# A change to a kernel

A Trainium2 kernel in raw Bass. Each change is traced through the code before it is run; then its result is given, and at the end why.

## The kernel

This version passes the check below. Parts that the changes do not touch are left out, as marked.

~~~python
from contextlib import ExitStack
import concourse.bass as bass
import numpy as np
from concourse import mybir
P = 128
F32 = mybir.dt.float32
U32 = mybir.dt.uint32
I32 = mybir.dt.int32
ALU = mybir.AluOpType
ACT = mybir.ActivationFunctionType
AX = mybir.AxisListType.X
EPS = 1e-5
class Signal:
    def __init__(self, sem, per, unit=1):
        self.sem, self.per, self.unit = sem, per, unit
    def at(self, b, k=None):
        k = self.per - 1 if k is None else k
        return (b * self.per + (k + 1)) * self.unit
def wait(eng, sig, b, k=None):
    if isinstance(b, int) and b < 0:
        return
    eng.wait_ge(sig.sem, sig.at(b, k))
def decoder_layer(nc, x, ctx_in, w_qkv, w_out, wq, bq, wk, bk, wv, bv, wo, bo, router_w, w1, b1, w2, b2, out):
    B, S, D = x.shape
    K2 = ctx_in.shape[1]
    E, _, F = w1.shape
    H = 16
    DH = D // H
    SEG = 128
    NSEG = S // SEG
    KEYS = SEG // 2
    KC = D // P
    FC = F // P
    HH = H // KC
    RT = 2
    RROWS, RH = P // RT, HH // RT
    NT = B * S // P
    TPB = S // P
    NTILE = NT + E - 1
    LIST = B * S
    LIST_ROWS = E * LIST + (E - 1) * P
    RW = 64
    SCALE = float(DH) ** -0.5
    CH = -(-HH * K2 // P)
    LASTROWS = HH * K2 - (CH - 1) * P
# ... lines 46 to 50 left out
    with ExitStack() as top:
        def alloc(stack, name, shape, dt=F32):
            return stack.enter_context(nc.sbuf_tensor(name, shape, dt))
        def psum(name, shape):
            return top.enter_context(nc.psum_tensor(name, shape, F32))
        def signal(name, per, unit=1):
            return Signal(top.enter_context(nc.semaphore(name)), per, unit)
        ps_s = psum("ps_s", [P, 2, 512])
        ps_t = psum("ps_t", [P, 2, 512])
        ps_m = psum("ps_m", [P, 3, 512])
# ... lines 61 to 73 left out
        before = alloc(top, "before", [P, RW])
# ... lines 75 to 100 left out
        with ExitStack() as part1:
            def sb1(name, shape, dt=F32):
                return alloc(part1, name, shape, dt)
# ... lines 104 to 113 left out
            xres = sb1("xres", [P, TPB, D])
            xT = sb1("xT", [P, KC, S])
            xkT = sb1("xkT", [P, KC, NSEG, KEYS])
            qT = sb1("qT", [P, KC, S])
# ... lines 118 to 145 left out
            x2s = sb1("x2s", [P, TPB, D])
            x2T = sb1("x2T", [P, KC, S])
        fill = x2T[:].rearrange("p c s -> p (c s)")
        assert LIST_ROWS % P == 0
        w_raw = [qxT, oTx, x1r, x2s]
        XR = 6
        SLOTS_AHEAD, ROWS_AHEAD = 4, 3
        with ExitStack() as part2:
            def sb2(name, shape, dt=F32):
                return alloc(part2, name, shape, dt)
# ... lines 156 to 169 left out
        lists = nc.dram_tensor("token_lists", (LIST_ROWS, 2), F32, kind="Internal").ap()
        x2_dram = nc.dram_tensor("x2_rows", (B * S, D), F32, kind="Internal").ap()
# ... lines 172 to 186 left out
        V_PIECES = [(c, h, max(h * K2, c * P) - c * P, max(h * K2, c * P) - h * K2,
                     min((h + 1) * K2, (c + 1) * P) - max(h * K2, c * P))
                    for h in range(HH) for c in range(CH) if max(h * K2, c * P) < min((h + 1) * K2, (c + 1) * P)]
        vx_placed = [signal(f"vx_placed{n}", len(V_PIECES), 16) for n in range(2)]
        x2_stored = [signal(f"x2_stored{t}", 1, 16) for t in range(TPB)]
        UN = {"a": 2, "x": 4}
        sc_done = {u: signal(f"sc_done_{u}", n) for u, n in UN.items()}
        pT_done = {u: signal(f"pT_done_{u}", n) for u, n in UN.items()}
        pv_done = {u: signal(f"pv_done_{u}", n) for u, n in UN.items()}
        max_done = {u: signal(f"max_done_{u}", n) for u, n in UN.items()}
        sub_done = {u: signal(f"sub_done_{u}", n) for u, n in UN.items()}
# ... lines 198 to 203 left out
        JN = {"xT": 2, "q": 2, "k": 1, "v": 2, "oa": 2, "x1T": 2, "ctxT": 1, "kx": 1, "qx": 2, "vx": 1, "ox": 2,
              "x2T": 2, "rt": 1, "rk": 1}
        computed = {j: signal(f"computed_{j}", n) for j, n in JN.items()}
        taken = {j: signal(f"taken_{j}", n) for j, n in JN.items()}
# ... lines 208 to 215 left out
        STAGES = ("max", "less_max", "is_max", "weigh", "first", "count", "onehot", "count_tile", "gate_sum", "gate",
                  "pick", "place")
        routed = signal("routed", len(STAGES))
# ... lines 219 to 221 left out
        part1_signals = [routed, gate_exp_done, token_stepped, x_loaded, xres_loaded,
                         ctx_loaded, *x2_stored, kblk_made, kxblk_made, x1r_made]
        for group in (sc_done, pT_done, pv_done, max_done, sub_done, exp_done, sum_done, rec_done, pT_copied,
                      scaled, o_taken, computed, taken, stats_done, mean_done, eps_added, rstd_done, ln_done):
            part1_signals += group.values()
        dve2 = signal("dve2", 1)
        fill_made = signal("fill_made", 1)
        lists_filled = signal("lists_filled", 2, 16)
        total_done = signal("total_done", 1)
        rows_cleared = signal("rows_cleared", 1)
        plan_made = signal("plan_made", 2)
        plan_spread = signal("plan_spread", 1)
        plan_ready = signal("plan_ready", 1)
        f_names = ("xgT_done", "xgT_copied", "h_done", "w1_copied_act", "w1_copied_dve",
                   "gelu_done", "y_done",
                   "bias_added", "res_done", "st3_done", "mv3_done", "ve3_done", "rs3_done", "ln3_done")
        f = {n: signal(n, 1) for n in f_names}
        gathered = [signal(f"gathered{m}", 1, 16) for m in range(XR)]
        b2_loaded = [signal(f"b2_loaded{m}", 1, 16) for m in range(XR)]
        slots_loaded = [signal(f"slots_loaded{m}", 1, 16) for m in range(XR)]
        stored = [signal(f"stored{m}", 1, 16) for m in range(XR)]
        def wait_ring(eng, ring, g, m, behind=0):
            wait(eng, ring[(m - behind) % XR], g + (m - behind) // XR)
        def exists(b):
            return not isinstance(b, int) or 0 <= b < B
        MB = 3
        JOBS = [
            [("ctxT", 0, 2), ("kx", 0, 2), ("ox", 0, 3), ("vx", 0, 2), ("x1T", 1, 2)],
            [("qx", 0, 2), ("qx", 1, 2)],
            [("x2T", 0, 3), ("ox", 1, 3)],
            [("oa", 0, 1), ("xT", 0, 0), ("xT", 1, 0)],
            [("k", 0, 0), ("rk", 0, 4), ("oa", 1, 1), ("v", 0, 0), ("q", 0, 0), ("q", 1, 0)],
            [("x2T", 1, 3), ("v", 1, 0), ("x1T", 0, 1), ("rt", 0, 3)],
        ]
        PE_ORDER = [
            ("job", "scores", "attend", "probT", "job"),
            ("scores", "attend", "probT"),
            ("attend", "probT", "scores"),
            ("attend", "scores", "probT"),
            ("attend", "probT", "scores", "job"),
            ("attend", "probT", "scores", "job"),
        ]
        ACT_ORDER = [
            ("job", "take_o", "probT", "job", "exp", "job"),
            ("take_o", "gate_exp", "probT", "job", "job", "exp", "job", "job"),
            ("probT", "take_o", "exp", "job", "job", "job"),
            ("take_o", "probT", "job", "job", "job", "exp", "job"),
            ("take_o", "probT", "job", "job", "exp", "job", "job"),
            ("probT", "take_o", "job", "job", "exp", "job", "job"),
        ]
        DVE_ORDER = [
            ("sum", "route", "reciprocal", "max", "route", "route", "less_max", "layernorm11", "job", "stats20", "mean20"),
            ("sum", "route", "reciprocal", "max", "route", "less_max", "layernorm20", "job"),
            ("sum", "route", "reciprocal", "max", "route", "less_max", "job", "job", "stats21", "mean21"),
            ("sum", "route", "reciprocal", "max", "route", "less_max", "job", "job", "stats10", "mean10"),
            ("sum", "reciprocal", "layernorm10", "max", "route", "less_max", "job", "job", "job", "stats11", "mean11"),
            ("layernorm21", "sum", "route", "reciprocal", "max", "route", "less_max"),
        ]
        POOL_ORDER = [
            ("rstd11", "scale"),
            ("rstd20", "scale", "kxblk"),
            ("scale",),
            ("scale", "x1r"),
            ("rstd10", "rstd21", "scale"),
            ("kblk", "scale", "enter"),
        ]
        FLAT = [j for step in JOBS for j in step]
        UNITS = [("a", 0), ("a", 1), ("x", 0), ("x", 1), ("x", 2), ("x", 3)]
        LAG = {"a": 1, "x": 2}
        LAST_LAG = 4
        RING_HELD = set()
        def job_before(g):
            for back in range(MB, 4 * len(FLAT), MB):
                it, m = divmod(g - back, len(FLAT))
                if exists(it - FLAT[m][2]):
                    return FLAT[m][0], FLAT[m][1], it - FLAT[m][2]
            return None
        def unit_at(n, i):
            it = i + n // 6
            kind, k = UNITS[n % 6]
            return kind, k, it - LAG[kind], (n % 6) % 2
        def unit_before(n, i, by):
            for back in range(by, 24, by):
                u = unit_at(n - back, i)
                if exists(u[2]):
                    return u[:3]
            return None
        def wait_for(eng, signals, event):
            if event is not None:
                wait(eng, signals[event[0]], event[2], event[1])
        def bank_of(n):
            return ps_m[:, n % MB, 0:256]
        def norm_of(what):
            return int(what[-2]), int(what[-1])
        def norm_batch(which, s, i):
            return i - (3 if which == 2 else 1 if s >= 3 else 2)
        def step_of(order, step, i, mine=lambda job: True):
            start = sum(len(s) for s in JOBS[:step])
            jobs = [(i * len(FLAT) + n, job, k, lag) for n, (job, k, lag) in enumerate(JOBS[step], start) if mine(job)]
            places = list(order) + ["job"] * (len(jobs) - order.count("job"))
            for what in places:
                if what != "job":
                    yield what, None
                elif jobs:
                    n, job, k, lag = jobs.pop(0)
                    if exists(i - lag):
                        yield what, (n, job, k, i - lag)
        block = top.enter_context(nc.Block())
        out_rows = out.rearrange("b s d -> (b s) d")
        def tail_of_part1(eng):
            for sig in part1_signals:
                eng.wait_ge(sig.sem, sig.at(B - 1))
            for sig in vx_placed:
                eng.wait_ge(sig.sem, sig.at(B // 2 - 1))
        N_LOADS = 7
        def for_tiles(eng, one, extra):
            for j in range(NTILE + extra):
                one(j, j // XR, j % XR)
        def w1_copy(eng, copy, c, name, j, m):
            e = eng.value_load(e_i[0:1, j:j + 1], min_val=0, max_val=E - 1)
            wait(eng, f["h_done"], j - 2)
            copy(w1b[:, m % 2, c, :], w1s[:, bass.ds(e, 1), c, :].rearrange("p a f -> p (a f)")).then_inc(
                f[name].sem, 1)
        def every_batch(eng, iteration):
            for i in range(B + LAST_LAG):
                iteration(eng, i)
        def settled(eng):
            eng.sem_inc(carried.sem, 1)
        def sp_iteration(sp, i):
            p, a, c, z = i, i - 1, i - 2, i - 3
            if exists(a):
                wait(sp, taken["oa"], a - 1, 1)
                sp.dma_start(xres[:], x_tiles(a)).then_inc(xres_loaded.sem, 16)
                wait(sp, computed["ctxT"], a - 1)
                sp.dma_start(ctx_s[0:K2, :], row_of(ctx_in, a)).then_inc(ctx_loaded.sem, 16)
            if exists(c):
                if c == 0:
                    sp.wait_ge(dve2.sem, 1)
                sp.wait_ge(taken["vx"].sem, taken["vx"].at(c))
                wait(sp, pv_done["x"], c - 2)
                vrows = vrow[:].rearrange("p (h g d) -> p h g d", h=KC, d=DH)
                for ch, h, row, key, n in V_PIECES:
                    at = (h - 2 * G0[ch]) * DH
                    sp.dma_start(vX[row:row + n, c % 2, ch, :, at:at + DH], vrows[key:key + n, :, h, :]).then_inc(
                        vx_placed[c % 2].sem, 16)
            if exists(z):
                sp.wait_ge(ln_done[2].sem, ln_done[2].at(z, 0))
                sp.dma_start(x2_tile(z, 0), x2s[:, 0, :]).then_inc(x2_stored[0].sem, 16)
                sp.wait_ge(ln_done[2].sem, ln_done[2].at(z, 1))
                sp.dma_start(x2_tile(z, 1), x2s[:, 1, :]).then_inc(x2_stored[1].sem, 16)
            if not isinstance(i, int) or i < B - 1:
                sp.wait_ge(computed["xT"].sem, computed["xT"].at(p))
                sp.dma_start(xs[:], x_tiles(p + 1)).then_inc(x_loaded.sem, 16)
        def row_of(t, b):
            if isinstance(b, int):
                return t[b]
            return t[bass.ds(b, 1)].rearrange("a s d -> (a s) d")
        def x_tiles(b):
            return row_of(x, b).rearrange("(t p) d -> p t d", p=P)
        def x2_tile(b, t):
            v = x2_dram.rearrange("(b t p) d -> b t p d", t=TPB, p=P)
            if isinstance(b, int):
                return v[b, t]
            return v[bass.ds(b, 1), t].rearrange("a p d -> (a p) d")
        def load_experts(sp, e):
            if isinstance(e, int):
                d1, d2, s1, s2 = w1s[:, e], w2s[:, e], w1[e], w2[e]
            else:
                d1 = w1s[:, bass.ds(e, 1)].rearrange("p a c f -> p (a c) f")
                d2 = w2s[:, bass.ds(e, 1)].rearrange("p a c f -> p (a c) f")
                s1 = w1[bass.ds(e, 1)].rearrange("a d f -> (a d) f")
                s2 = w2[bass.ds(e, 1)].rearrange("a d f -> (a d) f")
            sp.dma_start(d1, s1.rearrange("(c p) f -> p c f", p=P)).then_inc(experts_loaded.sem, 16)
            sp.dma_start(d2, s2.rearrange("(c p) d -> p c d", p=P)).then_inc(experts_loaded.sem, 16)
        @block.sync
        def _(sp):
            def load(dst, src):
                sp.dma_start(dst, src).then_inc(w_loaded.sem, 16)
            sp.dma_start(xs[:], x_tiles(0)).then_inc(x_loaded.sem, 16)
            sp.dma_start(wqkv_s[:], w_qkv.rearrange("(c p) n -> p c n", p=P)).then_inc(qkv_loaded.sem, 16)
            for n, w in enumerate((wq, wk, wv, wo)):
                sp.dma_start(w_raw[n][:], w.rearrange("(c p) d -> p c d", p=P)).then_inc(square_loaded.sem, 16)
            load(wout_s[:], w_out.rearrange("(c p) n -> p c n", p=P))
            load(router_s[:, :, 0:E], router_w.rearrange("(c p) n -> p c n", p=P))
            for dst, src in ((bq_s, bq), (bk_s, bk), (bv_s, bv)):
                with nc.allow_non_contiguous_dma("a bias of 256 values, by partition"):
                    load(dst[:], src.rearrange("(c p) -> p c", p=P))
            load(bo_s[:], bo.rearrange("(a d) -> a d", a=1).to_broadcast([P, D]))
            load(oTa[0:E * FC, 0, 0:P], b1.rearrange("e (c p) -> (e c) p", p=P))
            sp.wait_ge(fill_made.sem, 1)
            flat_lists = lists.rearrange("(p r) c -> p (r c)", p=P)
            half = LIST_ROWS // P // 2 * 2
            sp.dma_start(flat_lists[:, 0:half], fill[:, 0:half]).then_inc(lists_filled.sem, 16)
            sp.dma_start(flat_lists[:, half:], fill[:, 0:2 * (LIST_ROWS // P) - half]).then_inc(lists_filled.sem, 16)
            for i in range(B + LAST_LAG):
                sp_iteration(sp, i)
                if i < E:
                    load_experts(sp, i)
            sp.wait_ge(plan_ready.sem, 1)
            tail_of_part1(sp)
            for sig in entered:
                sp.wait_ge(sig.sem, sig.at(B - 1))
            def slots_load(j, g, m):
                row = sp.value_load(row_i[0:1, j:j + 1], min_val=0, max_val=LIST_ROWS - P)
                wait_ring(sp, slots_loaded, g, m, XR)
                with nc.allow_non_contiguous_dma("a token's number and weight"):
                    sp.dma_start(slots[:, j], lists[bass.ds(row, P), :]).then_inc(slots_loaded[m].sem, 16)
            def one(j, g, m):
                if j + SLOTS_AHEAD < NTILE:
                    slots_load(j + SLOTS_AHEAD, g + (m + SLOTS_AHEAD) // XR, (m + SLOTS_AHEAD) % XR)
                e = sp.value_load(e_i[0:1, j:j + 1], min_val=0, max_val=E - 1)
                wait(sp, f["bias_added"], j - XR)
                src = b2[bass.ds(e, 1), :].to_broadcast([P, D])
                sp.dma_start(b2r[:, m, :], src).then_inc(b2_loaded[m].sem, 16)
# ... lines 436 to 438 left out
        def transpose(dst, src):
            return nc.tensor.transpose(dst, src, ident[:])
        def pe_scores(pe, n, i):
            kind, k, b, par = unit_at(n, i)
            if not exists(b):
                return
            wait_for(pe, sub_done, unit_before(n, i, 1))
            if kind == "a":
                if b == 0:
                    pe.wait_ge(taken["q"].sem, taken["q"].at(b))
                if k == 0:
                    pe.wait_ge(kblk_made.sem, kblk_made.at(b))
                for h in range(KC):
                    for r in range(RT):
                        rows = slice(r * RROWS, (r + 1) * RROWS)
                        last = nc.tensor.matmul(ps_s[:, r, h * RH * KEYS:(h + 1) * RH * KEYS],
                                                qT[rows, h, k * SEG:(k + 1) * SEG],
                                                kblk[rows, h, k].rearrange("p h k -> p (h k)"), start=True, stop=True)
            else:
                if k == 0:
                    pe.wait_ge(taken["qx"].sem, taken["qx"].at(b))
                    pe.wait_ge(kxblk_made.sem, kxblk_made.at(b))
                t, h = k // 2, k % 2
                for r in range(RT):
                    rows = slice(r * RROWS, (r + 1) * RROWS)
                    last = nc.tensor.matmul(ps_s[:, r, 0:RH * K2], qxT[rows, h, t * P:(t + 1) * P],
                                            kxblk[rows, h].rearrange("p h k -> p (h k)"),
                                            start=True, stop=True)
            last.then_inc(sc_done[kind].sem, 1)
        def pe_probT(pe, n, i):
            kind, k, b, par = unit_at(n, i)
            if not exists(b):
                return
            pe.wait_ge(scaled[kind].sem, scaled[kind].at(b, k))
            width = H * KEYS if kind == "a" else HH * K2
            for c in range(-(-width // P)):
                cols = min(P, width - c * P)
                last = transpose(ps_t[0:cols, c // 4, (c % 4) * P:(c % 4) * P + P],
                                 prob[:, n % 3, c * P:c * P + cols])
            last.then_inc(pT_done[kind].sem, 1)
        def pe_attend(pe, n, i):
            kind, k, b, par = unit_at(n, i)
            if not exists(b):
                return
            pe.wait_ge(pT_copied[kind].sem, pT_copied[kind].at(b, k))
            if kind == "a":
                for h in range(KC):
                    for g in range(HH // 2):
                        r, of_row = divmod(g, RH // 2)
                        chunk = (r * KC + h) * (RH // 2) + of_row
                        pair = h * (HH // 2) + g
                        last = nc.tensor.matmul(ps_o[32 * g:32 * g + 32, h * P:(h + 1) * P],
                                                vA[:, k, 32 * pair:32 * pair + 32],
                                                probT[:, par, chunk * P:(chunk + 1) * P], start=True, stop=True)
            else:
                if k == 0:
                    pe.wait_ge(vx_placed[b % 2].sem, vx_placed[b % 2].at(b // 2))
                h = k % 2
                for part in range(2):
                    for g in range(HH // 2):
                        c = 2 * g * K2 // P + part
                        rows = LASTROWS if c == CH - 1 else P
                        off = 32 * (g - G0[c])
                        last = nc.tensor.matmul(ps_o[32 * g:32 * g + 32, 0:P], vX[0:rows, b % 2, c, h, off:off + 32],
                                                probT[0:rows, par, c * P:(c + 1) * P],
                                                start=(part == 0), stop=(part == 1))
            last.then_inc(pv_done[kind].sem, 1)
        def pe_job(pe, n, job, k, b, i):
            dst = bank_of(n)
            if (job, k) not in RING_HELD:
                wait_for(pe, taken, job_before(n))
            def project(lhs, rhs, dst=dst, width=D):
                for c in range(KC):
                    last = nc.tensor.matmul(dst[:, 0:width], lhs(c), rhs(c), start=(c == 0), stop=(c == KC - 1))
                return last
            cols = slice(k * P, (k + 1) * P)
            if job == "xT":
                if k == 0:
                    pe.wait_ge(x_loaded.sem, x_loaded.at(b))
                for c in range(KC):
                    last = transpose(dst[:, c * P:(c + 1) * P], xs[:, k, c * P:(c + 1) * P])
            elif job == "x1T":
                pe.wait_ge(ln_done[1].sem, ln_done[1].at(b, k))
                for c in range(KC):
                    last = transpose(dst[:, c * P:(c + 1) * P], x1[:, k, c * P:(c + 1) * P])
            elif job == "x2T":
                pe.wait_ge(ln_done[2].sem, ln_done[2].at(b, k))
                for c in range(KC):
                    last = transpose(dst[:, c * P:(c + 1) * P], x2s[:, k, c * P:(c + 1) * P])
            elif job == "ctxT":
                pe.wait_ge(ctx_loaded.sem, ctx_loaded.at(b))
                for c in range(KC):
                    last = nc.tensor.transpose(dst[:, c * P:c * P + K2], ctx_s[0:K2, c * P:(c + 1) * P],
                                               ident[0:K2, 0:K2])
            elif job == "q":
                last = project(lambda c: wqkv_s[:, c, cols], lambda c: xT[:, c, :])
            elif job == "k":
                pe.wait_ge(taken["xT"].sem, taken["xT"].at(b))
                for h in range(KC):
                    last = project(lambda c: wqkv_s[:, c, D + h * P:D + (h + 1) * P],
                                   lambda c: xkT[:, c].rearrange("p s k -> p (s k)"), dst[:, h * P:], P)
            elif job == "v":
                for c in range(KC):
                    heads = wqkv_s[:, c, 2 * D:3 * D].rearrange("p (g o d) -> p g o d", o=2, d=DH)
                    for o in range(2):
                        last = nc.tensor.matmul(dst[o * KEYS:(o + 1) * KEYS, 0:P], xkT[:, c, k, :], heads[:, :, o, :],
                                                start=(c == 0), stop=(c == KC - 1))
            elif job == "oa":
                pe.wait_ge(o_taken["a"].sem, o_taken["a"].at(b, k))
                last = project(lambda c: oTa[:, c, cols], lambda c: wout_s[:, c, :])
            elif job == "qx":
                if k == 0:
                    pe.wait_ge(taken["x1T"].sem, taken["x1T"].at(b))
                last = project(lambda c: wT[:, 0, c, cols], lambda c: x1T[:, c, :])
            elif job == "kx":
                pe.wait_ge(taken["ctxT"].sem, taken["ctxT"].at(b))
                for h in range(KC):
                    last = project(lambda c: wT[:, 1, c, h * P:(h + 1) * P],
                                   lambda c: ctxT[:, c, :], dst[:, h * P:], K2)
            elif job == "vx":
                for c in range(KC):
                    last = nc.tensor.matmul(dst[0:K2, 0:D], ctxT[:, c, :], wT[:, 2, c, :], start=(c == 0),
                                            stop=(c == KC - 1))
            elif job == "ox":
                pe.wait_ge(o_taken["x"].sem, o_taken["x"].at(b, 2 * k + 1))
                last = project(lambda c: oTx[:, c, cols], lambda c: wT[:, 3, c, :])
            elif job == "rt":
                pe.wait_ge(taken["x2T"].sem, taken["x2T"].at(b))
                for t in range(TPB):
                    last = project(lambda c: x2T[:, c, t * P:(t + 1) * P], lambda c: router_s[:, c, :],
                                   dst[:, t * RW:], RW)
            elif job == "rk":
                pe.wait_ge(routed.sem, routed.at(b, STAGES.index("count_tile")))
                nc.tensor.matmul(dst[:, 0:RW], tri[:], onehot[:], start=True, stop=False)
                last = nc.tensor.matmul(dst[:, 0:RW], ones[:], before[:], start=False, stop=True)
            last.then_inc(computed[job].sem, 1)
        def pe_weights(pe, s):
            if s == 0:
                pe.wait_ge(square_loaded.sem, square_loaded.at(0))
                pe.wait_ge(w_loaded.sem, 16 * N_LOADS)
                for job in ("xT", "q", "k", "v"):
                    pe.wait_ge(taken[job].sem, taken[job].at(0))
                for n in range(4):
# ... lines 582 to 610 left out
        def _(pe):
# ... lines 612 to 624 left out
            def gathered_rows(j, g, m):
                wait_ring(pe, gathered, g, m)
                for c in range(KC):
                    last = transpose(ps_x[m % 2][:, c * P:(c + 1) * P], xg[:, m, c * P:(c + 1) * P])
                last.then_inc(f["xgT_done"].sem, 1)
            def expert_of(j):
                return pe.value_load(e_i[0:1, j:j + 1], min_val=0, max_val=E - 1)
            def one(j, g, m):
# ... lines 633 to 646 left out
                if 1 <= j <= NTILE:
                    if j == NTILE:
                        wait(pe, f["gelu_done"], j - 1)
                        wait(pe, f["bias_added"], j - 3)
                    for c in range(FC):
                        last = nc.tensor.matmul(ps_m[:, (m - 1) % 2, 0:D], hT[:, (m - 1) % 2, c, :],
                                                w2s[:, bass.ds(e_before, 1), c, :].rearrange("p a f -> p (a f)"),
                                                start=(c == 0), stop=(c == FC - 1))
                    last.then_inc(f["y_done"].sem, 1)
            for _ in range(5):
                nc.tensor.matmul(ps_t[:, 0, :], ident[:], w1s[:, 0, 0, :], start=True, stop=True)
            gathered_rows(0, 0, 0)
            for_tiles(pe, one, 1)
        def act_probT(act, n, i):
            kind, k, b, par = unit_at(n, i)
            if not exists(b):
                return
            act.wait_ge(pT_done[kind].sem, pT_done[kind].at(b, k))
            if kind == "a":
                last = nc.scalar.copy(probT[:, par, :], ps_t[:].rearrange("p b n -> p (b n)"))
            else:
                nc.scalar.copy(probT[:, par, 0:512], ps_t[:, 0, :])
                last = nc.scalar.copy(probT[0:LASTROWS, par, 512:640], ps_t[0:LASTROWS, 1, 0:P])
            last.then_inc(pT_copied[kind].sem, 1)
        def act_take_o(act, n, i):
            kind, k, b, par = unit_at(n, i)
            if not exists(b):
                return
            act.wait_ge(pv_done[kind].sem, pv_done[kind].at(b, k))
            if kind == "a":
                last = nc.scalar.copy(oTa[:, :, k * SEG:(k + 1) * SEG],
                                      ps_o[:, 0:256].rearrange("p (c n) -> p c n", c=KC))
            else:
                t, h = k // 2, k % 2
                last = nc.scalar.copy(oTx[:, h, t * P:(t + 1) * P], ps_o[:, 0:P])
            last.then_inc(o_taken[kind].sem, 1)
        def act_exp(act, n, i):
            kind, k, b, par = unit_at(n, i)
            if not exists(b):
                return
            width = H * KEYS if kind == "a" else HH * K2
            act.wait_ge(sub_done[kind].sem, sub_done[kind].at(b, k))
            nc.scalar.activation(prob[:, n % 3, 0:width], prob[:, n % 3, 0:width], ACT.Exp,
                                 scale=SCALE).then_inc(exp_done[kind].sem, 1)
        def act_take(act, n, job, k, b):
            src = bank_of(n)
            act.wait_ge(computed[job].sem, computed[job].at(b, k))
            pair = src.rearrange("p (c n) -> p c n", c=KC)
            cols = slice(k * P, (k + 1) * P)
            if job == "xT":
                nc.scalar.copy(xT[:, :, cols], pair)
                grid = pair.rearrange("p c (r o k e) -> p c r o k e", o=2, k=8, e=2)
                dst = xkT[:, :, k].rearrange("p c (r o k) -> p c r o k", o=2, k=8)
                for o in range(2):
                    last = nc.scalar.copy(dst[:, :, :, o, :], grid[:, :, :, o, :, o])
            elif job == "q":
                last = nc.scalar.copy(qT[:, k, :], src)
            elif job == "k":
                last = nc.scalar.copy(kT[:].rearrange("p c s k -> p (c s k)"), src)
            elif job == "v":
                if isinstance(b, int) and b == 0:
                    act.wait_ge(dve2.sem, 1)
                dst = vA[:, k, :].rearrange("p (g o d) -> p g o d", o=2, d=DH)
                for o in range(2):
                    rows = slice(o * KEYS, (o + 1) * KEYS)
                    last = nc.scalar.copy(dst[rows, :, o, :], src[rows, 0:P].rearrange("p (g d) -> p g d", d=DH))
            elif job == "x1T":
                last = nc.scalar.copy(x1T[:, :, cols], pair)
            elif job == "ctxT":
                last = nc.scalar.copy(ctxT[:], pair[:, :, 0:K2])
            elif job == "vx":
                wait(act, vx_placed[(b - 1) % 2], (b - 1) // 2)
                last = nc.scalar.copy(vrow[0:K2, :], src[0:K2, :])
            elif job == "kx":
                for c in range(KC):
                    last = nc.scalar.activation(kxT[:, c, :], pair[:, c, 0:K2], ACT.Identity, bias=bk_s[:, c:c + 1])
            elif job == "qx":
                last = nc.scalar.activation(qxT[:, k, :], src, ACT.Identity, bias=bq_s[:, k:k + 1])
            elif job == "x2T":
                last = nc.scalar.copy(x2T[:, :, cols], pair)
            elif job == "rt":
                last = nc.scalar.copy(logits[:], src[:, 0:TPB * RW].rearrange("p (t e) -> p t e", t=TPB)[:, :, 0:E])
            last.then_inc(taken[job].sem, 1)
        BY_DVE = ("oa", "ox", "rk")
        def act_gate_exp(act, b):
            if not exists(b):
                return
            act.wait_ge(routed.sem, routed.at(b, STAGES.index("less_max")))
            nc.scalar.activation(lexp[:].rearrange("p t e -> p (t e)"), ldif[:].rearrange("p t e -> p (t e)"),
                                 ACT.Exp).then_inc(gate_exp_done.sem, 1)
        def act_weights(act, s):
            if s == 0:
                act.wait_ge(squares_done.sem, 1)
                for n in range(4):
                    nc.scalar.copy(wT[:, n].rearrange("p c d -> p (c d)"), w_banks[n])
                nc.scalar.copy(b1t[:], ps_m[:, 1, 0:E * FC]).then_inc(wT_drained.sem, 1)
                act.wait_ge(consts_ready.sem, 1)
                act.wait_ge(lists_filled.sem, lists_filled.at(0))
        def act_iteration(act, i):
            for s in range(6):
                for what, job in step_of(ACT_ORDER[s], s, i, lambda j: j not in BY_DVE):
                    if what == "probT":
                        act_probT(act, s - 2, i)
                    elif what == "take_o":
                        act_take_o(act, s - 3, i)
                    elif what == "exp":
                        act_exp(act, s, i)
                    elif what == "gate_exp":
                        act_gate_exp(act, i - 4)
                    else:
                        act_take(act, *job)
                if isinstance(i, int) and i == 1:
                    act_weights(act, s)
        @block.scalar
        def _(act):
            every_batch(act, act_iteration)
            act.wait_ge(plan_ready.sem, 1)
            tail_of_part1(act)
            def rows_copy(j, m):
                act.wait_ge(f["xgT_done"].sem, f["xgT_done"].at(j))
                nc.scalar.copy(xgT[:, m % 2, :], ps_x[m % 2][:, 0:D]).then_inc(f["xgT_copied"].sem, 1)
            def one(j, g, m):
                if j + 1 < NTILE:
                    w1_copy(act, nc.scalar.copy, 0, "w1_copied_act", j + 1, m + 1)
                if j < NTILE:
                    e = act.value_load(e_i[0:1, j:j + 1], min_val=0, max_val=E - 1)
                    act.wait_ge(f["h_done"].sem, f["h_done"].at(j))
                    for c in range(FC):
                        last = nc.scalar.activation(hT[:, m % 2, c, :], ps_s[:, m % 2, c * P:(c + 1) * P], ACT.Gelu,
                                                    bias=b1t[:, bass.ds(e * FC + c, 1)])
                    last.then_inc(f["gelu_done"].sem, 1)
                if j + 1 < NTILE:
                    rows_copy(j + 1, m + 1)
            act.wait_ge(experts_loaded.sem, 32 * E)
            w1_copy(act, nc.scalar.copy, 0, "w1_copied_act", 0, 0)
            rows_copy(0, 0)
            for_tiles(act, one, 0)
        def unit_views(kind, par, third):
            if kind == "a":
                return (ps_s[:].rearrange("p b (h k) -> p (b h) k", k=KEYS),
                        prob[:, third, :].rearrange("p (h k) -> p h k", k=KEYS), H, mx[:, par, :],
                        mx[:, par, :, None].to_broadcast([P, H, KEYS]))
            return (ps_s[:, :, 0:4 * K2].rearrange("p b (h k) -> p b h k", k=K2),
                    prob[:, third, 0:HH * K2].rearrange("p (b h k) -> p b h k", b=2, k=K2), HH,
                    mx[:, par, 0:HH].rearrange("p (b h) -> p b h", b=2),
                    mx[:, par, 0:HH].rearrange("p (b h) -> p b h", b=2)[:, :, :, None].to_broadcast([P, 2, 4, K2]))
        def dve_max(dve, n, i):
            kind, k, b, par = unit_at(n, i)
            if not exists(b):
                return
            s, p, _, m, mb = unit_views(kind, par, n % 3)
            dve.wait_ge(sc_done[kind].sem, sc_done[kind].at(b, k))
            nc.vector.tensor_reduce(m, s, axis=AX, op=ALU.max).then_inc(max_done[kind].sem, 1)
        def dve_less_max(dve, n, i):
            kind, k, b, par = unit_at(n, i)
            if not exists(b):
                return
            s, p, _, m, mb = unit_views(kind, par, n % 3)
            dve.wait_ge(max_done[kind].sem, max_done[kind].at(b, k))
            nc.vector.tensor_tensor(p, s, mb, ALU.subtract).then_inc(sub_done[kind].sem, 1)
        def dve_sum(dve, n, i):
            kind, k, b, par = unit_at(n, i)
            if not exists(b):
                return
            heads, width = (H, KEYS) if kind == "a" else (HH, K2)
            dve.wait_ge(exp_done[kind].sem, exp_done[kind].at(b, k))
            nc.vector.tensor_reduce(den[:, par, 0:heads],
                                    prob[:, n % 3, 0:heads * width].rearrange("p (h k) -> p h k", k=width),
                                    axis=AX, op=ALU.add).then_inc(sum_done[kind].sem, 1)
        def dve_reciprocal(dve, n, i):
            kind, k, b, par = unit_at(n, i)
            if not exists(b):
                return
            heads = H if kind == "a" else HH
            dve.wait_ge(sum_done[kind].sem, sum_done[kind].at(b, k))
            nc.vector.reciprocal(rden[:, par, 0:heads], den[:, par, 0:heads]).then_inc(rec_done[kind].sem, 1)
        def dve_take(dve, n, job, k, b):
            src = bank_of(n)
            dve.wait_ge(computed[job].sem, computed[job].at(b, k))
            if job == "rk":
                nc.vector.tensor_copy(rank[:], src[:, 0:TPB * E].rearrange("p (t e) -> p t e", t=TPB)).then_inc(
                    taken[job].sem, 1)
                return
            which = 1 if job == "oa" else 2
            s = sums(which, k)
            if job == "oa":
                if k == 0:
                    dve.wait_ge(xres_loaded.sem, xres_loaded.at(b))
# ... lines 835 to 838 left out
        def dve_stats(dve, which, k, b):
            if not exists(b):
                return
            wait(dve, taken["oa" if which == 1 else "ox"], b, k)
            nc.vector.bn_stats(st[:, 2 * (which - 1) + k, :], sums(which, k)[:]).then_inc(stats_done[which].sem, 1)
        def dve_mean(dve, which, k, b):
            if not exists(b):
                return
            q = 2 * (which - 1) + k
            dve.wait_ge(stats_done[which].sem, stats_done[which].at(b, k))
            nc.vector.bn_aggr(mv[:, q, :], st[:, q, :]).then_inc(mean_done[which].sem, 1)
        def sums(which, k):
            return ((sum1, sum1b), (sum2, sum2b))[which - 1][k]
        def dve_layernorm(dve, which, k, b):
            if not exists(b):
                return
            q = 2 * (which - 1) + k
            dve.wait_ge(rstd_done[which].sem, rstd_done[which].at(b, k))
            if which == 1:
                dst = x1
            else:
                wait(dve, x2_stored[k], b - 1)
                dst = x2s
            nc.vector.tensor_scalar(dst[:, k, :], sums(which, k)[:], mv[:, q, 0:1], rstd[:, q:q + 1],
                                    ALU.subtract, ALU.mult).then_inc(ln_done[which].sem, 1)
        def dve_route(dve, stage, b):
            if not exists(b):
                return
            n = STAGES.index(stage)
            if n == 0:
                dve.wait_ge(taken["rt"].sem, taken["rt"].at(b))
                wait(dve, routed, b - 1)
            else:
                dve.wait_ge(routed.sem, routed.at(b, n - 1))
# ... lines 873 to 895 left out
            elif stage == "gate":
                for t in range(TPB):
                    wait(dve, entered[t], b - 1)
                last = nc.vector.reciprocal(member[:, :, 1], lsum[:])
            elif stage == "pick":
                dve.wait_ge(taken["rk"].sem, taken["rk"].at(b))
                last = nc.vector.tensor_tensor(rank[:], rank[:], hot, ALU.mult)
            elif stage == "place":
# ... lines 904 to 906 left out
        def dve_weights(dve, s):
            if s == 1:
                dve.wait_ge(wT_ready.sem, 1)
                dve.wait_ge(w_loaded.sem, 16 * N_LOADS)
                nc.vector.tensor_tensor(bo_s[:], ps_m[:, 2, 0:D], bo_s[:], ALU.add).then_inc(bo_ready.sem, 1)
                dve.wait_ge(consts_ready.sem, 1)
# ... lines 913 to 935 left out
        def _(dve):
# ... lines 937 to 946 left out
            def link(ins):
                chain[0] += 1
                ins.then_inc(dve2.sem, 1)
                dve.wait_ge(dve2.sem, chain[0])
# ... lines 951 to 970 left out
            def one(j, g, m):
                two_back, three_back = 2 <= j <= NTILE + 1, 3 <= j <= NTILE + 2
                q, r = (m - 2) % 2, (m - 2) % XR
                if two_back:
                    wait(dve, f["y_done"], j - 2)
                    wait_ring(dve, b2_loaded, g, m, 2)
                    nc.vector.tensor_tensor(yb[:, q, :], ps_m[:, q, 0:D], b2r[:, r, :], ALU.add).then_inc(
                        f["bias_added"].sem, 1)
                if three_back:
                    q3, r3 = (m - 3) % 2, (m - 3) % XR
                    wait(dve, f["rs3_done"], j - 3)
                    wait_ring(dve, stored, g, m, 3 + XR)
                    nc.vector.tensor_scalar(yo[:, r3, :], ys[:, q3, :], mv3[:, q3, 0:1], rs3[:, q3:q3 + 1],
                                            ALU.subtract, ALU.mult).then_inc(f["ln3_done"].sem, 1)
                if two_back:
                    wait(dve, f["bias_added"], j - 2)
                    nc.vector.scalar_tensor_tensor(ys[:, q, :], yb[:, q, :], slots[:, j - 2, 1:2], xg[:, r, :],
                                                   ALU.mult, ALU.add).then_inc(f["res_done"].sem, 1)
                if j + 1 < NTILE:
                    w1_copy(dve, nc.vector.tensor_copy, 1, "w1_copied_dve", j + 1, m + 1)
                if two_back:
                    wait(dve, f["res_done"], j - 2)
                    nc.vector.bn_stats(st3[:, q, :], ys[:, q, :]).then_inc(f["st3_done"].sem, 1)
                    wait(dve, f["st3_done"], j - 2)
                    settled(dve)
                    nc.vector.bn_aggr(mv3[:, q, :], st3[:, q, :]).then_inc(f["mv3_done"].sem, 1)
                    wait(dve, f["mv3_done"], j - 2)
                    nc.vector.tensor_scalar(ve3[:, q:q + 1], mv3[:, q, 1:2], EPS, None, ALU.add).then_inc(
                        f["ve3_done"].sem, 1)
# ... lines 1000 to 1002 left out
        def pool_rstd(pool, which, k, b):
            if not exists(b):
                return
            q = 2 * (which - 1) + k
            pool.wait_ge(mean_done[which].sem, mean_done[which].at(b, k))
            nc.gpsimd.tensor_tensor(ve[:, q:q + 1], mv[:, q, 1:2], eps[:], ALU.add).then_inc(eps_added[which].sem, 1)
            pool.wait_ge(eps_added[which].sem, eps_added[which].at(b, k))
            nc.gpsimd.tensor_tensor(rstd[:, q:q + 1], ve[:, q:q + 1], neg_half[:], ALU.pow).then_inc(
                rstd_done[which].sem, 1)
        def pool_scale(pool, n, i):
            kind, k, b, par = unit_at(n, i)
            if not exists(b):
                return
            heads, width = (H, KEYS) if kind == "a" else (HH, K2)
            pool.wait_ge(rec_done[kind].sem, rec_done[kind].at(b, k))
            p = prob[:, n % 3, 0:heads * width].rearrange("p (h k) -> p h k", k=width)
            nc.gpsimd.tensor_tensor(p, p, rden[:, par, 0:heads, None].to_broadcast([P, heads, width]),
                                    ALU.mult).then_inc(scaled[kind].sem, 1)
        def pool_kxblk(pool, b):
            if not exists(b):
                return
            pool.wait_ge(taken["kx"].sem, taken["kx"].at(b))
            for h in range(KC):
                last = nc.gpsimd.tensor_tensor(kxblk[:, h], kxT[:, h, None, :].to_broadcast([P, RH, K2]),
                                               kmask[:, :, None].to_broadcast([P, RH, K2]), ALU.mult)
            last.then_inc(kxblk_made.sem, 1)
        def pool_x1r(pool, b):
            if not exists(b):
                return
            pool.wait_ge(ln_done[1].sem, ln_done[1].at(b))
            nc.gpsimd.tensor_tensor(x1r[:], x1[:], bo_s[:, None, :].to_broadcast([P, TPB, D]),
                                    ALU.add).then_inc(x1r_made.sem, 1)
        def pool_kblk(pool, b):
            if not exists(b):
                return
            pool.wait_ge(taken["k"].sem, taken["k"].at(b))
            for h in range(KC):
                last = nc.gpsimd.tensor_tensor(
                    kblk[:, h], kT[:, h, :, None, :].to_broadcast([P, NSEG, RH, KEYS]),
                    kmask[:, None, :, None].to_broadcast([P, NSEG, RH, KEYS]), ALU.mult)
            last.then_inc(kblk_made.sem, 1)
        def pool_weights(pool, s):
            if s == 5:
                pool.wait_ge(bo_ready.sem, 1)
                pool.wait_ge(lists_filled.sem, lists_filled.at(0))
# ... lines 1048 to 1065 left out
        def pool_enter(pool, b):
            if not exists(b):
                return
            if isinstance(b, int) and b == 0:
                pool.sem_inc(token_stepped.sem, 1)
            else:
                for t in range(TPB):
                    wait(pool, entered[t], b - 1)
                settled(pool)
                nc.gpsimd.tensor_tensor(member_no, member_no, batch_step[:], ALU.add).then_inc(
# ... lines 1076 to 1084 left out
        def _(pool):
            made = [0]
            def link(ins):
                made[0] += 1
                ins.then_inc(consts_made.sem, 1)
                pool.wait_ge(consts_made.sem, made[0])
# ... lines 1091 to 1127 left out
            def gather(j, g, m):
                wait_ring(pool, slots_loaded, g, m)
                nc.gpsimd.indirect_dma_start(xg[:, m, :], None, x2_dram,
                                             bass.IndirectOffsetOnAxis(ap=slots_no[:, j, 0:1], axis=0),
                                             bounds_check=B * S - 1, oob_is_err=False).then_inc(gathered[m].sem, 16)
            def one(j, g, m):
                if j + ROWS_AHEAD < NTILE:
                    gather(j + ROWS_AHEAD, g + (m + ROWS_AHEAD) // XR, (m + ROWS_AHEAD) % XR)
                if j >= 4:
                    r = (m - 4) % XR
                    wait(pool, f["ln3_done"], j - 4)
                    nc.gpsimd.indirect_dma_start(out_rows,
                                                 bass.IndirectOffsetOnAxis(ap=slots_no[:, j - 4, 0:1], axis=0),
                                                 yo[:, r, :], None, bounds_check=B * S - 1,
                                                 oob_is_err=False).then_inc(stored[r].sem, 16)
                if 2 <= j <= NTILE + 1:
                    q = (m - 2) % 2
                    wait(pool, f["ve3_done"], j - 2)
                    nc.gpsimd.tensor_tensor(rs3[:, q:q + 1], ve3[:, q:q + 1], neg_half[:], ALU.pow).then_inc(
                        f["rs3_done"].sem, 1)
# ... lines 1148 to 1152 left out
_INS = ["x", "ctx_1024", "L0_attn_W_qkv", "L0_attn_W_out", "L0_xattn_Wq", "L0_xattn_bq", "L0_xattn_Wk",
        "L0_xattn_bk", "L0_xattn_Wv", "L0_xattn_bv", "L0_xattn_Wo", "L0_xattn_bo", "L0_ffn_router_w", "L0_ffn_w1",
        "L0_ffn_b1", "L0_ffn_w2", "L0_ffn_b2"]
def kernel(**inputs):
# ... lines 1157 to 1160 left out
    for name in _INS:
        a = np.ascontiguousarray(inputs[name])
        arrays[f"in_{name}"] = a
        args.append(nc.dram_tensor(f"in_{name}", a.shape, mybir.dt.from_np(a.dtype), kind="ExternalInput").ap())
    shape = inputs["x"].shape
    args.append(nc.dram_tensor("out", shape, mybir.dt.float32, kind="ExternalOutput").ap())
# ... lines 1167 to 1170 left out
~~~

## The check

Each version is built for the chip and then run in the instruction-level simulator with its race detector on. The run must end, and the outputs must be finite and agree with the reference within bounds. A version can fail by a data race, a semaphore race, a deadlock, NaN or inf, wrong values, a read of memory that it has not written, or a refusal by the build. The simulator fills memory that was never written with NaN and refuses most reads of bytes that still belong to an earlier tile.

## Change 1, to the kernel above

~~~diff
--- before.py
+++ after.py
@@ -289,7 +289,7 @@
         UNITS = [("a", 0), ("a", 1), ("x", 0), ("x", 1), ("x", 2), ("x", 3)]
         LAG = {"a": 1, "x": 2}
         LAST_LAG = 4
-        RING_HELD = set()
+        RING_HELD = {("kx", 0), ("oa", 0), ("oa", 1), ("ox", 0), ("ox", 1), ("rk", 0), ("rt", 0), ("x2T", 0), ("xT", 0)}
         def job_before(g):
             for back in range(MB, 4 * len(FLAT), MB):
                 it, m = divmod(g - back, len(FLAT))
@@ -358,7 +358,6 @@
                 if c == 0:
                     sp.wait_ge(dve2.sem, 1)
                 sp.wait_ge(taken["vx"].sem, taken["vx"].at(c))
-                wait(sp, pv_done["x"], c - 2)
                 vrows = vrow[:].rearrange("p (h g d) -> p h g d", h=KC, d=DH)
                 for ch, h, row, key, n in V_PIECES:
                     at = (h - 2 * G0[ch]) * DH
@@ -715,7 +714,6 @@
             elif job == "ctxT":
                 last = nc.scalar.copy(ctxT[:], pair[:, :, 0:K2])
             elif job == "vx":
-                wait(act, vx_placed[(b - 1) % 2], (b - 1) // 2)
                 last = nc.scalar.copy(vrow[0:K2, :], src[0:K2, :])
             elif job == "kx":
                 for c in range(KC):
~~~

### Trace

1. Hunks.
 - `RING_HELD` goes from empty to nine jobs: kx, oa 0/1, ox 0/1, rk, rt, x2T 0, xT 0. In `pe_job` these skip `wait_for(pe, taken, job_before(n))`, the guard on the three banks of `ps_m`.
 - SP loses `wait(sp, pv_done["x"], c - 2)` before writing `vX[:, c % 2]`.
 - ACT loses `wait(act, vx_placed[(b - 1) % 2], (b - 1) // 2)` before writing `vrow`.

2. Numbering. FLAT has 22 jobs: ctxT 0, kx 1, ox0 2, vx 3, x1T1 4, qx0 5, qx1 6, x2T0 7, ox1 8, oa0 9, xT0 10, xT1 11, k 12, rk 13, oa1 14, v0 15, q0 16, q1 17, x2T1 18, v1 19, x1T0 20, rt 21. The bank is `n % 3`. A predecessor is 3 back, or further where that job does not exist. ACT and VectorE queues are strict FIFO according to the Trainium skill, so a later completion there follows earlier work.

3. Is `vX` still read when SP rewrites it? Batch c-2's last x unit (n=5) is taken by ACT in iteration c+1, step 2, after `pv_done[kind].at(b, k)`. SP waits `taken["vx"].at(c)`, which ACT gives in iteration c+2, step 0. The take follows the attend, so the order survives. For c = 0, 1 the removed wait was empty.

4. Is `vrow` still being read by DMA when ACT rewrites it for b? PE's x attend of b-1, k=0 waits `vx_placed[b % 2].at(b // 2)`, the full count of all V_PIECES. ACT's take_o of that unit (n=2, iteration b+1, step 5) waits `pv_done`, and the vx take is in iteration b+2, step 0. The same chain keeps two groups of DMAs off one `vx_placed` semaphore.

5. kx: predecessor x1T0 of iteration i-1, taken by ACT in step 5. `pe.wait_ge(taken["ctxT"].sem, ...)` is a later ACT completion. rt: predecessor x2T1 of the same batch; `taken["x2T"].at(b)` is the second take. Both hold.

6. oa0: predecessor qx1, or v1 of iteration 0 at i=1. It waits `o_taken["a"]`, given by ACT in step 3 (n = s-3 = 0), later than either. oa1: predecessor xT1 (ACT step 3), and `o_taken` comes in ACT step 4. At i=B xT1 is absent and the predecessor is ox1, taken by DVE in step 2; scores in PE step 4 wait `sub_done` of unit 3, a DVE step 3 result, provided scores run at n=s (pe_iteration is partly left out). xT0: predecessor x2T0 (ACT step 2); oa0, just ahead on PE, has waited ACT step 3. At i=0 there is no predecessor. At i=1 the skipped wait is for q1 of batch 0, and `pe_weights` waits that anyway.

7. ox0: predecessor rt or v0 of i-1; `o_taken["x"].at(b, 1)` is given by ACT in step 0 of i, which suffices. ox1: predecessor qx0; at i=B+2 it is ox0, taken by DVE. x2T0, ahead on PE, waits `ln_done[2].at(b, 0)` for the same batch, which follows that take. x2T0: predecessor x1T1, covered by qx0's `taken["x1T"]`; at i=B+2 it is ox1 of B+1, covered by the later DVE layernorm.

8. rk: while i < B the predecessor is xT0, and job k, earlier in the same PE step, waits `taken["xT"].at(b)`. For i ≥ B neither k nor xT exists. Then, up to i=B+2, the predecessor is x2T0 (13-7=6, same bank) with b=i-3. Take i=B+2: x2T0 of batch B-1 is written in PE step 2 and read by ACT's step 2 `nc.scalar.copy(x2T[:, :, cols], pair)`. rk of batch B-2 then writes that bank in PE step 4. What orders them?

9. PE between them: ox1 waits `o_taken["x"].at(B-1, 3)`, but ACT_ORDER[2] puts take_o before the job. Step 3 has no oa0 or xT; no unit exists, since x needs b=B and a needs B+1. rk's own wait is `routed.at(b, count_tile)`, from DVE. The twelve routes split 3,2,2,2,1,2, so count_tile is DVE step 3. Its ACT links are ahead of the copy. DVE's ox1 take waits only PE. The first PE wait on this `taken["x2T"]` is rt, in step 5. No printed line orders the copy before rk.

10. i=B+1 looks the same: exp of unit 2 precedes the x2T0 job in ACT_ORDER[2], so probT and scores do not order it. i=B is covered by oa0's wait. pe_iteration and parts of dve_route are unseen.

11. Weighing: the two removed waits close through ACT order, and eight held jobs close. rk in the drain iterations leaves a PE write and an ACT read of one `ps_m` bank unordered. The copy would usually finish early, so values may be right, but a detector that follows semaphores should report a data race.

Verdict before the run: it fails with a data race (chance of passing: 33 in 100).

### Result

The version failed with a data race.

~~~text
PsumBankConflict: PSUM bank conflict (core 0): PE WRITE(ps_m) and the earlier Activation READ(ps_m) both use PSUM bank 4, partitions 0-31, and nothing orders them: the earlier instruction is Activation instruction #735 and engine PE is only synchronized with Activation instructions through #734.
Prior Instruction I-8734 : ACT TensorCopy wait:S[computed_x2T]>=29 out=[dt.float32@x2T_set:[[512, 128], [256, 2], [1, 128]]] in=[dt.float32@ps_m_set:[[1536, 128], [1, 256]]]  update:S[taken_x2T]++1
Current Instruction I-5077 :  PE Matmult wait:S[routed]>=164 out=[dt.float32@ps_m_set:[[1536, 128], [1, 64]]] in=[dt.float32@onehot_set:[[64, 128], [1, 64]], dt.float32@tri_set:[[128, 128], [1, 128]]] start_tensor_calc=True stop_tensor_calc=False tile_size=(128, 128) tile_position=(0, 0) 
~~~

## Trying a fix

Step 10 found this. `computed_x2T>=29` is ACT's copy of x2T 0, batch 14; `routed>=164` is 13*12+8, `rk` of batch 13. Both fall in iteration 17, likely B+1. The `("rk", 0)` entry in `RING_HELD` skipped the only bank guard; restore that guard.

~~~diff
--- before.py
+++ after.py
@@ -290,5 +290,5 @@
         LAG = {"a": 1, "x": 2}
         LAST_LAG = 4
-        RING_HELD = {("kx", 0), ("oa", 0), ("oa", 1), ("ox", 0), ("ox", 1), ("rk", 0), ("rt", 0), ("x2T", 0), ("xT", 0)}
+        RING_HELD = {("kx", 0), ("oa", 0), ("oa", 1), ("ox", 0), ("ox", 1), ("rt", 0), ("x2T", 0), ("xT", 0)}
         def job_before(g):
             for back in range(MB, 4 * len(FLAT), MB):
~~~

`rk` again waits for `taken` of its bank's predecessor, so PE cannot write before ACT's copy ends. The passing version had this wait, so no count changes and no deadlock should arise. The other eight jobs and both removed DMA waits keep the orders found in the trace. The remaining risk is `oa` 1 at i=B, whose cover rests on the likely placement of scores in the left-out `pe_iteration`. Chance of passing: 90 in 100.

The patched version passed the check.

The run confirms the patch in simulation; the patched version was not run on a chip. It cures the fault, giving up one of nine `RING_HELD` entries. Its wait also returns where order already existed, as through job k's `taken["xT"]`. "likely B+1" rests on B, which is not printed, and the forecast's placement of scores rests on left-out lines. The eight other entries and two removed waits passed together; no run tested a hunk alone.

## Why change 1 failed

The deciding rule, no unordered access by two engines to one bank and quadrant, is in the message and in the Trainium skill, page "PSUM — Partial Sum Buffer". Before the change, rk's wait on `taken` of `job_before(n)`, here `taken["x2T"]`, protected the copy directly.

On a chip an overlap raises `PSUM_COLLISION`, and an early write would spoil unread data. How often timing allows it is not run.

The trace in hindsight. The forecast was right, and for the right cause. Steps 8 to 10 decided it. B is not printed: i = 17 fits step 9's i=B+2 if B is 15, or step 10's i=B+1 if B is 16. Since step 10 finds the same gap at i=B+1 and the first report is at i = 17, 16 is the likelier. Step 9 does not name the ACT link of `routed`: DVE takes ox 1 in step 2, before count_tile, and ox 1 waited for take_o in ACT step 2, so the link reaches into ACT step 2, though still not to the copy. Steps 6, 9 and 10 rest in part on `pe_iteration`, and step 9 also on the left-out code that walks `DVE_ORDER`; the result settles that no hidden line orders the pair. It does not by itself prove steps 3 and 4, but the patched version keeps both removed waits out and passes, which supports them in simulation.

To carry over. When a bank-reuse wait is dropped because another job's wait implies it, check the drain iterations too: the implying job may no longer exist and the bank's previous user may be a different job.
